# A change to a kernel

A Trainium2 kernel in raw Bass. Each change is traced through the code before it is run; then its result is given, and at the end why.

## The inputs

The reference program's inputs, by name, type and shape:

~~~text
x: float32 [8, 256, 512]
ctx_2048: float32 [8, 256, 512]
L0_xattn_Wq: float32 [512, 512]
L0_xattn_bq: float32 [512]
L0_xattn_Wkv: float32 [512, 1024]
L0_xattn_bkv: float32 [1024]
L0_xattn_Wp: float32 [512, 512]
L0_xattn_bp: float32 [512]
L0_ffn_w_gating: float32 [2, 512, 2048]
L0_ffn_w_linear: float32 [2048, 512]
~~~

## The kernel

This version passes the check below. Parts that the changes do not touch are left out, as marked.

~~~python
import concourse.bass as bass
from concourse import mybir
from contextlib import ExitStack
import math
FP32 = mybir.dt.float32
BF16 = mybir.dt.bfloat16
FP16 = mybir.dt.float16
FP8 = mybir.dt.float8e4
U8 = mybir.dt.uint8
U16 = mybir.dt.uint16
ALU = mybir.AluOpType
ACT = mybir.ActivationFunctionType
AX_X = mybir.AxisListType.X
P = 128
T = 2048
D = 512
H = 16
HD = D // H
NT = T // P
DC = D // P
# ... lines 21 to 29 left out
ROUND = 12582912.0
LN255 = math.log(255.0)
SCALE = float(1.0 / math.sqrt(HD))
# ... lines 33 to 35 left out
def wait(eng, sem, value):
    if isinstance(value, int) and value <= 0:
        return
    eng.wait_ge(sem, value)
def carry(eng, passed):
    eng.sem_inc(passed, 1)
def projections(nc, x2, c2, A_Wq, A_bq, A_Wkv, A_bkv, keep):
    k3T, vint, vsum, vscale, qint, stats, ident, identb = keep
    ctx = ExitStack()
    with ctx:
        sb = lambda name, shape, dt: ctx.enter_context(nc.sbuf_tensor(name, shape, dt))
        pb = lambda name: ctx.enter_context(nc.psum_tensor(name, [P, BANK], FP32))
        sem = lambda name: ctx.enter_context(nc.semaphore(name))
        Wkv = sb("Wkv", [P, DC, 2 * D], FP32)
        Wq = sb("Wq", [P, DC, D], FP32)
        ctx_in = sb("ctx_in", [P, 2, D], FP32)
        x_in = sb("x_in", [P, 2, D], FP32)
        ctxT = sb("ctxT", [P, 2, DC, P], FP32)
        xT = sb("xT", [P, 2, DC, P], FP32)
        bk = sb("bk", [P, D], FP32)
        bv = sb("bv", [P, D], FP32)
        bq = sb("bq", [P, D], FP32)
        kf = sb("kf", [P, H, HD], FP32)
# ... lines 59 to 64 stand in the diff
        std = sb("std", [P, 1], FP32)
        rstd = sb("rstd", [P, 1], FP32)
        kmax = sb("kmax", [P, H], FP32)
        kscale = sb("kscale", [P, H], FP32)
        krecip = sb("krecip", [P, H], FP32)
        qmax = sb("qmax", [P, H], FP32)
        qscale = sb("qscale", [P, H], FP32)
        qrecip = sb("qrecip", [P, H], FP32)
        vm4 = sb("vm4", [P, DC], FP32)
        vr4 = sb("vr4", [P, DC], FP32)
        vdiag = sb("vdiag", [P, DC, P], FP32)
        ones = sb("ones", [P, P], FP32)
        ps_ctxT = pb("ps_ctxT")
        ps_xT = pb("ps_xT")
        ps_k, ps_v, ps_q = pb("ps_k"), pb("ps_v"), pb("ps_q")
        ps_kT = [ctx.enter_context(nc.psum_tensor(f"ps_kT{i}", [P, HB, P], BF16)) for i in range(2)]
        k_cols = k3T[:, :, :].rearrange("p h (c r e) -> p h c r e", r=P, e=2)
        s_wkv, s_wq, s_bias = sem("wkv_in"), sem("wq_in"), sem("biases_in")
        s_ctx = [sem(f"ctx_in{i}") for i in range(2)]
# ... lines 84 to 86 left out
        s_k_ps, s_v_ps, s_q_ps = sem("k_in_psum"), sem("v_in_psum"), sem("q_in_psum")
        s_bn, s_mv, s_rstd, s_xn = sem("bn_done"), sem("mean_var"), sem("rstd_done"), sem("x_normalised")
        s_var, s_std = sem("variance_eps"), sem("std_done")
        s_kf, s_kmax, s_kscale, s_krecip = sem("k_biased"), sem("k_max"), sem("k_scale"), sem("k_recip")
        s_kdiv, s_kround, s_kval = sem("k_divided"), sem("k_rounded"), sem("k_value")
        s_khi, s_krest, s_kmid, s_klo = sem("k_hi"), sem("k_rest"), sem("k_mid"), sem("k_lo")
        s_kT_ps, s_k3T = sem("k_transposed_in_psum"), sem("k_transposed")
        s_vf, s_vmax = sem("v_biased"), sem("v_max")
        s_qf, s_qmax, s_qscale, s_qrecip = sem("q_biased"), sem("q_max"), sem("q_scale"), sem("q_recip")
        s_qdiv, s_qint = sem("q_divided"), sem("q_rounded")
# ... lines 97 to 101 left out
        s_stat, s_qkept, s_passed = sem("q_stats"), sem("q_scale_kept"), sem("passed")
        with nc.Block() as block:
            @block.sync
            def _(sp):
# ... lines 106 to 110 left out
                with sp.Fori(0, NT // 2 - 1) as i:
                    for p in range(2):
# ... lines 113 to 115 left out
                        sp.dma_start(ctx_in[:, p, :], c2[bass.ds((n + 2) * P, P), :]).then_inc(s_ctx[p], 16)
                        sp.wait_ge(s_xT_ps, n + 1)
                        carry(sp, s_passed)
                        sp.dma_start(x_in[:, p, :], x2[bass.ds((n + 2) * P, P), :]).then_inc(s_x[p], 16)
                for p in range(2):
                    sp.wait_ge(s_ctx[p], 16 * (NT // 2))
                    sp.wait_ge(s_x[p], 16 * (NT // 2))
            @block.gpsimd
            def _(pool):
                nc.gpsimd.memset(ident[:, :], 0.0).then_inc(s_ident0, 1)
                pool.wait_ge(s_ident0, 1)
                nc.gpsimd.affine_select(out=ident[:, :], in_=ident[:, :], compare_op=ALU.not_equal, fill=1.0,
                                        base=0, pattern=[[-1, P]], channel_multiplier=1).then_inc(s_ident, 1)
                pool.wait_ge(s_ident, 1)
                nc.gpsimd.tensor_copy(identb[:, :], ident[:, :]).then_inc(s_identb, 1)
                nc.gpsimd.memset(ones[:, :], 1.0).then_inc(s_ones, 1)
            @block.scalar
            def _(act):
                act.dma_start(Wkv[:, :, :], A_Wkv.rearrange("(c p) n -> p c n", p=P)).then_inc(s_wkv, 16)
# ... lines 135 to 147 stand in the diff
                    act.wait_ge(s_ctxT_ps, n + 1)
                    wait(act, s_v_ps, n - 1)
                    nc.scalar.copy(ctxT[:, p, :, :], ps_ctxT[:, :].rearrange("p (c t) -> p c t", c=DC)).then_inc(s_ctxT, 1)
# ... lines 151 to 169 stand in the diff
                pe.wait_ge(s_identb, 1)
                def k_transposes(n, p):
                    pe.wait_ge(s_klo, n + 1)
                    for b in range(2):
                        wait(pe, s_k3T, n * 2 - 1 + b)
                        for h in range(HB):
                            last = nc.tensor.transpose(ps_kT[b][0:PARTS * HD, h, :],
                                                       krep[:, p, b * HB + h, :, :].rearrange("t a d -> t (a d)"), identb[:, :])
                        last.then_inc(s_kT_ps, 1)
                def q_product(n, p):
                    pe.wait_ge(s_xT, n + 1)
                    wait(pe, s_qf, n)
                    for c in range(DC):
                        last = nc.tensor.matmul(ps_q[:, :], xT[:, p, c, :], Wq[:, c, :],
                                                start=(c == 0), stop=(c == DC - 1))
                    last.then_inc(s_q_ps, 1)
                def body(i, n, p):
                    pe.wait_ge(s_ctx[p], 16 * (i + 1))
                    wait(pe, s_ctxT, n)
                    for c in range(DC):
                        last = nc.tensor.transpose(ps_ctxT[:, c * P:(c + 1) * P], ctx_in[:, p, c * P:(c + 1) * P], ident[:, :])
                    last.then_inc(s_ctxT_ps, 1)
                    pe.wait_ge(s_xn, n + 1)
                    wait(pe, s_xT, n)
                    for c in range(DC):
                        last = nc.tensor.transpose(ps_xT[:, c * P:(c + 1) * P], x_in[:, p, c * P:(c + 1) * P], ident[:, :])
                    last.then_inc(s_xT_ps, 1)
# ... lines 197 to 205 stand in the diff
                        last = nc.tensor.matmul(ps_k[:, :], ctxT[:, p, c, :], Wkv[:, c, 0:D],
                                                start=(c == 0), stop=(c == DC - 1))
                    last.then_inc(s_k_ps, 1)
                    wait(pe, s_vf, n)
                    for c in range(DC):
# ... lines 211 to 224 stand in the diff
                pe.wait_ge(s_vdiag, DC)
                pe.wait_ge(s_ones, 1)
                for c in range(DC):
                    last = nc.tensor.matmul(ps_xT[:, c * P:(c + 1) * P], ones[:, :], vdiag[:, c, :], start=True, stop=True)
                last.then_inc(s_vrow, 1)
            @block.vector
            def _(dve):
# ... lines 232 to 259 stand in the diff
                    carry(dve, s_passed)
# ... lines 261 to 283 stand in the diff
                    nc.vector.tensor_tensor(kf[:, :, :], kf[:, :, :], krecip[:, :].unsqueeze(2).broadcast_to([P, H, HD]),
                                            ALU.mult).then_inc(s_kdiv, 1)
                    dve.wait_ge(s_kdiv, n + 1)
                    nc.vector.tensor_scalar(kflat, kflat, ROUND, -ROUND, ALU.add, ALU.add).then_inc(s_kround, 1)
# ... lines 288 to 309 stand in the diff
                dve.wait_ge(s_stat, 2)
                nc.vector.tensor_scalar(stats[:, 0:NT, 1, :], stats[:, 0:NT, 0, :], -1.0, None, ALU.mult).then_inc(s_stat, 1)
                dve.wait_ge(s_vmT, 1)
                nc.vector.tensor_reduce(vm4[:, :], ps_ctxT[:, :].rearrange("p (c t) -> p c t", c=DC),
                                        axis=AX_X, op=ALU.max).then_inc(s_vm4, 1)
                dve.wait_ge(s_vm4, 1)
                nc.vector.tensor_scalar(vscale[:, :], vm4[:, :], 1.0 / 127.0, 1e-8, ALU.mult, ALU.max).then_inc(s_vs, 1)
                dve.wait_ge(s_vs, 1)
                nc.vector.reciprocal(vr4[:, :], vscale[:, :]).then_inc(s_vr, 1)
                dve.wait_ge(s_vr, 1)
                for c in range(DC):
                    nc.vector.tensor_scalar(vdiag[:, c, :], ident[:, :], vr4[:, c:c + 1], None, ALU.mult).then_inc(s_vdiag, 1)
                dve.wait_ge(s_vrow, 1)
                nc.vector.tensor_tensor(Vf[:, :, :], Vf[:, :, :], ps_xT[:, :].unsqueeze(1).broadcast_to([P, NT, D]),
                                        ALU.mult).then_inc(s_vdiv, 1)
                dve.wait_ge(s_vdiv, 1)
                nc.vector.tensor_scalar(vint[:, :, :], Vf[:, :, :], ROUND, -ROUND, ALU.add, ALU.add).then_inc(s_vint, 1)
                dve.wait_ge(s_vint, 1)
                v4 = vint[:, :, :].rearrange("p (b a) d -> p b a d", a=4)
                nc.vector.tensor_tensor(vsum[:, :, :], v4[:, :, 0, :], v4[:, :, 1, :], ALU.add).then_inc(s_vpair, 1)
                dve.wait_ge(s_vpair, 1)
                nc.vector.tensor_tensor(vsum[:, :, :], vsum[:, :, :], v4[:, :, 2, :], ALU.add).then_inc(s_vpair, 1)
                dve.wait_ge(s_vpair, 2)
                nc.vector.tensor_tensor(vsum[:, :, :], vsum[:, :, :], v4[:, :, 3, :], ALU.add).then_inc(s_vsum, 1)
                dve.wait_ge(s_vsum, 1)
def attention(nc, x2, A_Wp, A_bp, A_wg, A_wl, x1_d, wg_d, wl_d, keep, x1_mv):
    k3T, vint, vsum, vscale, qint, stats, ident, identb = keep
    WG = 2 * D * F // P // NT
    WL = F * D // P // NT
# ... lines 339 to 344 left out
    with ctx:
        sb = lambda name, shape, dt: ctx.enter_context(nc.sbuf_tensor(name, shape, dt))
        sem = lambda name: ctx.enter_context(nc.semaphore(name))
        prob = sb("prob", [P, PBUF, T], U8)
        probT = sb("probT", [P, 2, NT, GROUP, P], FP16)
        qrep = sb("qrep", [P, H, PARTS, HD], BF16)
        q3T = sb("q3T", [P, H, P], BF16)
        Wp = sb("Wp", [P, DC, D], FP32)
        bp = sb("bp", [P, D], FP32)
        xres = sb("xres", [P, D], FP32)
        x1 = sb("x1", [P, D], FP32)
        attn = sb("attn", [P, DC, P], FP32)
        attnT = sb("attnT", [P, DC, P], FP32)
        rsum = sb("rsum", [P, H, HD], FP32)
# ... lines 359 to 397 left out
        def tile_loop(eng, body):
            body(0, True)
            with eng.Fori(1, NT) as t:
                body(t, False)
        with nc.Block() as block:
            @block.sync
            def _(sp):
                sp.dma_start(Wp[:, :, :], A_Wp.rearrange("(c p) n -> p c n", p=P)).then_inc(s_Wp, 16)
                sp.dma_start(bp[:, :], A_bp.partition_broadcast(P)).then_inc(s_bp, 16)
                def body(t, first):
                    if not first:
                        sp.wait_ge(s_x1, t)
                        carry(sp, s_passed)
                    sp.dma_start(xres[:, :], x2[bass.ds(t * P, P), :]).then_inc(s_xres, 16)
                tile_loop(sp, body)
            @block.gpsimd
            def _(pool):
                nc.gpsimd.memset(minus[:, :], -1024.0).then_inc(s_const, 1)
                def q_repeat(t):
                    src = qint[:, bass.ds(t * D, D)].rearrange("p (h d) -> p h d", h=H)
                    nc.gpsimd.tensor_copy(qrep[:, :, :, :], src.unsqueeze(2).broadcast_to([P, H, PARTS, HD])).then_inc(s_qrep, 1)
                q_repeat(0)
                pool.wait_ge(s_bp, 16)
                def spread(t):
                    pool.wait_ge(s_rtotal, t * NG + NG)
                    carry(pool, s_passed)
                    nc.gpsimd.tensor_copy(rsum[:, :, :], rtotal[:, :].unsqueeze(2).broadcast_to([P, H, HD])).then_inc(s_rsum, 1)
                    pool.wait_ge(s_xres, 16 * (t + 1))
                    nc.gpsimd.tensor_tensor(xres[:, :], xres[:, :], bp[:, :], ALU.add).then_inc(s_xb, 1)
                def store(t):
                    pool.wait_ge(s_x1, t + 1)
                    pool.dma_start(x1_d[bass.ds(t * P, P), :], x1[:, :]).then_inc(s_x1out, 16)
                    pool.wait_ge(s_x1out, (t + 1) * 16)
                def body(t, first):
                    wait(pool, s_wsum, t)
                    pool.dma_start(w_in[:, 0:WG], wg_flat[bass.ds(t, 1), :, :].rearrange("a p c -> p (a c)")).then_inc(s_win, 16)
                    pool.dma_start(w_in[:, WG:WC], wl_flat[bass.ds(t, 1), :, :].rearrange("a p c -> p (a c)")).then_inc(s_win, 16)
                    pool.wait_ge(s_qT, t * 2 + 2)
                    carry(pool, s_passed)
                    q_repeat(t + 1)
                    if not first:
                        spread(t - 1)
                    pool.wait_ge(s_win, t * 32 + 32)
                    carry(pool, s_passed)
                    nc.gpsimd.tensor_scalar(w_sig[:, :], w_in[:, :], E4M3_SHIFT, 0.0, ALU.mult, ALU.max).then_inc(s_wabs, 1)
                    nc.gpsimd.tensor_scalar(w_neg[:, :], w_in[:, :], -E4M3_SHIFT, 0.0, ALU.mult, ALU.max).then_inc(s_wabs, 1)
                    pool.wait_ge(s_wabs, t * 3 + 2)
                    nc.gpsimd.tensor_tensor(w_sig[:, :], w_sig[:, :], w_neg[:, :], ALU.add).then_inc(s_wabs, 1)
                    pool.wait_ge(s_wabs, t * 3 + 3)
                    carry(pool, s_passed)
                    nc.gpsimd.tensor_scalar(w_sig[:, :], w_sig[:, :], E4M3_LEAST, None, ALU.max).then_inc(s_wsig, 1)
                    pool.wait_ge(s_wsig, t + 1)
                    nc.gpsimd.tensor_tensor(w_in[:, :], w_in[:, :], w_sig[:, :], ALU.add).then_inc(s_wsum, 1)
                    pool.wait_ge(s_wsum, t + 1)
                    wait(pool, s_wout, t * 32)
                    nc.gpsimd.tensor_tensor(w_out[:, :], w_in[:, :], w_sig[:, :], ALU.subtract).then_inc(s_wr, 1)
                    pool.wait_ge(s_wr, t + 1)
                    pool.dma_start(wgd_flat[bass.ds(t, 1), :, :].rearrange("a p c -> p (a c)"), w_out[:, 0:WG]).then_inc(s_wout, 16)
                    pool.dma_start(wld_flat[bass.ds(t, 1), :, :].rearrange("a p c -> p (a c)"), w_out[:, WG:WC]).then_inc(s_wout, 16)
                    if not first:
                        store(t - 1)
                tile_loop(pool, body)
# ... lines 460 to 464 left out
            def _(pe):
                def pv_part(t, g, c):
# ... lines 467 to 470 left out
                    for kb in range(4 * c, 4 * c + 4):
                        for j in range(GROUP):
                            last = nc.tensor.matmul(pm[j * HD:(j + 1) * HD, 0:P],
                                                    vint[:, kb, g * P + j * HD:g * P + (j + 1) * HD],
# ... lines 475 to 493 left out
                def q_transposes(t, b):
                    pe.wait_ge(s_qrep, t + 1)
                    for h in range(HB):
                        last = nc.tensor.transpose(pq[0:PARTS * HD, h, :],
                                                   qrep[:, b * HB + h, :, :].rearrange("t a d -> t (a d)"), identb[:, :])
                    last.then_inc(s_qT, 1)
                def prob_transposes(t, h):
                    pe.wait_ge(s_exp, t * (2 * H) + 2 * (h + 1))
                    wait(pe, s_probT, t * H + h)
# ... lines 503 to 505 left out
                def jobs(h, t, first):
                    if h == 0:
                        if not first:
                            pe.wait_ge(s_attn, t * NG - 1)
                        q_transposes(t, 1)
                    if not first:
# ... lines 512 to 523 left out
                    for g, at in ((0, 6), (1, 10), (2, 14)):
                        if h in (at, at + 1):
                            if h == at and g == 0:
                                if first:
# ... lines 528 to 530 left out
                            if h == at and g == 1:
                                if first:
# ... lines 533 to 542 left out
                def scores(t, h, half, first):
                    if h % HB == 0 and half == 0:
                        pe.wait_ge(s_q3T, t * 2 + h // HB + 1)
                    if half == 0:
                        slot = 0
                        wait(pe, s_copy, t * H + h)
                    else:
                        slot = 1 + h % 2
                        wait(pe, s_exp, t * (2 * H) + 2 * (h - 1))
                    for u in range(2):
                        last = nc.tensor.matmul(ps[:, slot, u * BANK:(u + 1) * BANK], q3T[0:PARTS * HD, h, :],
                                                k3T[0:PARTS * HD, h, half * HALF + u * BANK:half * HALF + (u + 1) * BANK],
                                                start=True, stop=True)
                    last.then_inc(s_scores, 1)
                def body(t, first):
                    scores(t, 0, 0, first)
                    for h in range(H):
                        scores(t, h, 1, first)
                        if h >= 2:
                            prob_transposes(t, h - 2)
                        elif not first:
                            prob_transposes(t - 1, H + h - 2)
                        if h < H - 1:
                            scores(t, h + 1, 0, first)
                        jobs(h, t, first)
# ... lines 568 to 570 left out
                tile_loop(pe, body)
# ... lines 572 to 581 left out
            def _(dve):
                def totals(t, g):
                    hs = slice(g * GROUP, (g + 1) * GROUP)
                    dve.wait_ge(s_exp, t * (2 * H) + 2 * GROUP * (g + 1))
                    if g == 0:
                        wait(dve, s_rsum, t)
                    nc.vector.tensor_tensor(total[:, hs], halves[:, hs, 0], halves[:, hs, 1], ALU.add).then_inc(s_total, 1)
                    dve.wait_ge(s_total, t * NG + g + 1)
                    nc.vector.reciprocal(rtotal[:, hs], total[:, hs]).then_inc(s_rtotal, 1)
                def split_words(t, h):
                    g, j = h // GROUP, h % GROUP
                    dve.wait_ge(s_pT, t * H + h + 1)
                    wait(dve, s_pv, t * NG + g - 1)
# ... lines 595 to 599 left out
                def q_columns(t, b):
                    dve.wait_ge(s_qT, t * 2 + b + 1)
                    nc.vector.tensor_copy(q3T[0:PARTS * HD, b * HB:(b + 1) * HB, :], pq[0:PARTS * HD, :, :]).then_inc(s_q3T, 1)
                def scaled(t, g):
                    dve.wait_ge(s_pv, t * NG + g + 1)
                    if g == 0:
                        wait(dve, s_attnT, t)
                    nc.vector.tensor_scalar(attn[:, g, :], pm[:, 0:P], vscale[:, g:g + 1], None, ALU.mult).then_inc(s_attn, 1)
                def normalise(t):
                    dve.wait_ge(s_R, t + 1)
                    nc.vector.tensor_tensor(attnT[:, :, :], attn[:, :, :], pm[:, :].rearrange("p (c t) -> p c t", c=DC),
                                            ALU.mult).then_inc(s_attnT, 1)
                def residual(t):
                    dve.wait_ge(s_proj, t + 1)
                    dve.wait_ge(s_xb, t + 1)
                    nc.vector.tensor_tensor(x1[:, :], pm[:, :], xres[:, :], ALU.add).then_inc(s_x1, 1)
                    dve.wait_ge(s_x1, t + 1)
                    nc.vector.bn_stats(bn[:, :], x1[:, :]).then_inc(s_bn, 1)
                def moments(t):
                    dve.wait_ge(s_bn, t + 1)
                    carry(dve, s_passed)
                    nc.vector.bn_aggr(mv[:, :], bn[:, :]).then_inc(s_mv, 1)
                    dve.wait_ge(s_mv, t + 1)
                    nc.vector.tensor_copy(x1_mv[:, bass.ds(t, 1), :].rearrange("p a m -> p (a m)"), mv[:, :]).then_inc(s_kept, 1)
                def body(t, first):
                    wait(dve, s_bias, t * H)
                    nc.vector.tensor_copy(qs_dve[:, :, :], stats[:, bass.ds(t, 1), 1:3, :].rearrange("p a s h -> p (a s) h")).then_inc(s_qsd, 1)
                    for h in range(H):
                        dve.wait_ge(s_copy, t * H + h + 1)
                        dve.wait_ge(s_scores, t * (2 * H) + 2 * h + 2)
                        wait(dve, s_bias, t * H + h)
# ... lines 631 to 635 left out
                        wait(dve, s_exp, t * (2 * H) + 2 * (h - 3))
                        nc.vector.tensor_scalar(bias[:, h % 4:h % 4 + 1], running[:, HALF - 1:HALF], qs_dve[:, 1, h:h + 1],
                                                qs_dve[:, 0, h:h + 1], ALU.add, ALU.mult).then_inc(s_bias, 1)
                        if h >= 2:
                            split_words(t, h - 2)
                        elif not first:
# ... lines 642 to 648 left out
                        if not first:
# ... lines 650 to 653 left out
                            if h == 5:
                                normalise(t - 1)
                            if h == 9:
                                residual(t - 1)
                            if h == 10:
                                moments(t - 1)
# ... lines 660 to 662 left out
                tile_loop(dve, body)
# ... lines 664 to 668 left out
                normalise(last)
                residual(last)
                moments(last)
                dve.wait_ge(s_kept, NT)
            @block.scalar
            def _(act):
                def copy_scores(t, h):
                    act.wait_ge(s_scores, t * (2 * H) + 2 * h + 1)
                    wait(act, s_exp, t * (2 * H) + 2 * (h - 2) + 1)
                    nc.scalar.copy(copies[:, h % 2, :], ps[:, 0, :]).then_inc(s_copy, 1)
                def exps(t, h):
                    act.wait_ge(s_bias, t * H + h + 1)
                    wait(act, s_pT, t * H + h - PBUF + 1)
                    if h % GROUP == 0:
                        wait(act, s_total, (t - 1) * NG + h // GROUP + 1)
# ... lines 684 to 690 left out
                def body(t, first):
                    for h in range(H):
                        copy_scores(t, h)
                        if h > 0:
                            exps(t, h - 1)
                        else:
                            if not first:
                                exps(t - 1, H - 1)
                            wait(act, s_exp, t * (2 * H))
                            nc.scalar.copy(qs_act[:, :], stats[:, bass.ds(t, 1), 0, :].rearrange("p a h -> p (a h)")).then_inc(s_qsa, 1)
                            act.wait_ge(s_qsa, t + 1)
                tile_loop(act, body)
                exps(NT - 1, H - 1)
def ffn(nc, x1_d, wg_d, wl_d, out2, x1_mv, identb):
# ... lines 705 to 711 left out
    with ctx:
        sb = lambda name, shape, dt: ctx.enter_context(nc.sbuf_tensor(name, shape, dt))
        pb = lambda name: ctx.enter_context(nc.psum_tensor(name, [P, BANK], FP32))
        sem = lambda name: ctx.enter_context(nc.semaphore(name))
        wg = sb("wg", [P, 2, DC, F], BF16)
        wl = sb("wl", [P, HT, D], BF16)
        yT = sb("yT", [P, DC, T], BF16)
        x1 = sb("x1c", [P, NT, D], FP32)
        std = sb("std2", [P, NT], FP32)
        rstd = sb("rstd2", [P, NT], FP32)
        y8 = sb("y8", [P, 2, D], FP8)
        y16 = sb("y16", [P, 2, D], BF16)
# ... lines 724 to 730 left out
        ob = sb("ob", [P, TT, D], BF16)
        of = sb("of", [P, TT, D], FP32)
# ... lines 733 to 735 left out
        y_ps = [ps_o[i][:, 0:D // 2].bitcast(BF16).rearrange("p (c t) -> p c t", c=DC) for i in range(TT)]
# ... lines 737 to 746 left out
        with nc.Block() as block:
# ... lines 748 to 760 left out
            def _(act):
# ... lines 762 to 770 left out
                for t in range(NT):
                    act.wait_ge(s_yT_ps, t + 1)
                    nc.scalar.copy(yT[:, :, t * P:(t + 1) * P], y_ps[t % 4]).then_inc(s_yT, 1)
                def body(c, first):
                    for h in range(HT):
                        n = c * HT + h
                        b = h % 2
                        act.wait_ge(s_g, n + 1)
                        wait(act, s_gelu, n - 1)
                        nc.scalar.copy(gate[:, b, :], ps_g[b][:, :]).then_inc(s_gate, 1)
                        act.wait_ge(s_gate, n + 1)
                        wait(act, s_prod, n - 1)
                        nc.scalar.activation(gelu[:, b, :], gate[:, b, :], ACT.Gelu_apprx_tanh).then_inc(s_gelu, 1)
                    for a in range(TT):
                        act.wait_ge(s_o, c * TT + a + 1)
                        wait(act, s_of, (c - 1) * TT + a + 1)
                        nc.scalar.copy(ob[:, a, :], ps_o[a][:, :]).then_inc(s_ob, 1)
                body(0, True)
                with act.Fori(1, NC) as c:
                    body(c, False)
            @block.vector
            def _(dve):
                nc.vector.tensor_scalar(x1_mv[:, :, 1], x1_mv[:, :, 1], EPS, None, ALU.add).then_inc(s_var, 1)
                dve.wait_ge(s_std, 1)
                nc.vector.reciprocal(rstd[:, :], std[:, :]).then_inc(s_rstd, 1)
                dve.wait_ge(s_rstd, 1)
                for t in range(NT):
                    if t % TT == 0:
                        dve.wait_ge(s_x1[t // TT], 16)
                    wait(dve, s_y16, t - 1)
                    nc.vector.tensor_scalar(y8[:, t % 2, :], x1[:, t, :], x1_mv[:, t, 0:1], rstd[:, t:t + 1],
                                            ALU.subtract, ALU.mult, saturate=False).then_inc(s_y8, 1)
                    dve.wait_ge(s_y8, t + 1)
                    wait(dve, s_yT_ps, t - 1)
                    nc.vector.tensor_copy(y16[:, t % 2, :], y8[:, t % 2, :]).then_inc(s_y16, 1)
                def body(c, first, par=None):
                    for h in range(HT):
                        n = c * HT + h
                        b = h % 2
                        dve.wait_ge(s_u, n + 1)
                        nc.vector.tensor_copy(up[:, b, :], ps_u[b][:, :]).then_inc(s_up, 1)
                        dve.wait_ge(s_up, n + 1)
                        dve.wait_ge(s_gelu, n + 1)
                        nc.vector.tensor_tensor(act_b[:, b, :], gelu[:, b, :], up[:, b, :], ALU.mult).then_inc(s_prod, 1)
                        dve.wait_ge(s_prod, n + 1)
                        wait(dve, s_hid, n - 1)
                        nc.vector.tensor_scalar(sig[:, b, :], act_b[:, b, :], -E4M3_SHIFT, E4M3_LEAST,
                                                ALU.mult, ALU.max).then_inc(s_sig, 1)
                        dve.wait_ge(s_sig, 2 * n + 1)
                        nc.vector.scalar_tensor_tensor(out=sig[:, b, :], in0=act_b[:, b, :], scalar=E4M3_SHIFT,
                                                       in1=sig[:, b, :], op0=ALU.mult, op1=ALU.max).then_inc(s_sig, 1)
                        dve.wait_ge(s_sig, 2 * n + 2)
                        nc.vector.tensor_tensor(summed[:, b, :], act_b[:, b, :], sig[:, b, :], ALU.add).then_inc(s_sum, 1)
                    for a in range(TT):
                        dve.wait_ge(s_ob, c * TT + a + 1)
                        if a == 0:
                            wait(dve, s_store, c * 16)
                        nc.vector.tensor_tensor(of[:, a, :], ob[:, a, :], x1[:, c * TT + a, :], ALU.add).then_inc(s_of, 1)
                for c in range(NC):
                    body(c, c == 0, c % 2)
            @block.gpsimd
            def _(pool):
                def body(c, first):
                    for h in range(HT):
                        n = c * HT + h
                        pool.wait_ge(s_sum, n + 1)
                        wait(pool, s_lin, n - 3)
                        nc.gpsimd.tensor_tensor(hid[:, h % 4, :], summed[:, h % 2, :], sig[:, h % 2, :], ALU.subtract).then_inc(s_hid, 1)
                body(0, True)
                for c in range(1, NC):
                    body(c, False)
            @block.tensor
            def _(pe):
                def linear(c, h):
                    pe.wait_ge(s_hid, c * HT + h + 1)
                    for a in range(TT):
                        if h == 0:
                            wait(pe, s_ob, (c - 1) * TT + a + 1)
# ... lines 849 to 857 left out
                def body(c, first):
                    for h in range(HT):
                        n = c * HT + h
                        b = h % 2
                        if h % 2 == 0 and c == 0:
                            pe.wait_ge(s_w[h // 2], 48)
                        if h == 0:
                            pe.wait_ge(s_yT, TT * (c + 1))
                        wait(pe, s_gate, n - 1)
                        for k in range(DC):
                            last = nc.tensor.matmul(ps_g[b][:, :], wg[:, 0, k, h * P:(h + 1) * P],
                                                    yT[:, k, c * TC:(c + 1) * TC], start=(k == 0), stop=(k == DC - 1))
                        last.then_inc(s_g, 1)
                        wait(pe, s_up, n - 1)
                        for k in range(DC):
                            last = nc.tensor.matmul(ps_u[b][:, :], wg[:, 1, k, h * P:(h + 1) * P],
                                                    yT[:, k, c * TC:(c + 1) * TC], start=(k == 0), stop=(k == DC - 1))
                        last.then_inc(s_u, 1)
                        if h >= LAG:
                            linear(c, h - LAG)
                    for h in range(HT - LAG, HT):
                        linear(c, h)
                for t in range(NT):
                    pe.wait_ge(s_y16, t + 1)
                    wait(pe, s_yT, t - 3)
# ... lines 883 to 885 left out
                for c in range(NC):
                    body(c, c == 0)
def build(nc, A_x, A_ctx, A_Wq, A_bq, A_Wkv, A_bkv, A_Wp, A_bp, A_wg, A_wl, out):
# ... lines 889 to 891 left out
    x1_d = nc.dram_tensor("x1_scratch", (T, D), FP32, kind="Internal").ap()
    wg_d = nc.dram_tensor("wg_scratch", (2, D, F), BF16, kind="Internal").ap()
    wl_d = nc.dram_tensor("wl_scratch", (F, D), BF16, kind="Internal").ap()
    with nc.sbuf_tensor("x1_mv", [P, NT, 2], FP32) as x1_mv, nc.sbuf_tensor("identb", [P, P], BF16) as identb:
      ctx = ExitStack()
      with ctx:
        sb = lambda name, shape, dt: ctx.enter_context(nc.sbuf_tensor(name, shape, dt))
        keep = (
            sb("k3T", [P, H, T], BF16),
            sb("vint", [P, NT, D], FP16),
            sb("vsum", [P, NT // 4, D], FP16),
            sb("vscale", [P, DC], FP32),
            sb("qint", [P, (NT + 1) * D], BF16),
            sb("stats", [P, NT, 3, H], FP32),
# ... lines 906 to 909 left out
        with nc.Block() as block:
            @block.vector
            def _(dve):
                nc.vector.memset(keep[4][:, NT * D:], 0.0).then_inc(s_pad, 1)
# ... lines 914 to 934 left out
~~~

## The check

Each version is built for the chip and then run in the instruction-level simulator with its race detector on. The run must end, and the outputs must be finite and agree with the reference within bounds. A version can fail by a data race, a semaphore race, a deadlock, NaN or inf, wrong values, a read of memory that it has not written, or a refusal by the build. The simulator fills memory that was never written with NaN and refuses most reads of bytes that still belong to an earlier tile. The race detector takes semaphore waits and drains, with what follows from them, as order. Queue order serves between TensorE's matmuls and transposes, except in the row-tile case below; on another engine it does not order a compute instruction's write after an earlier compute instruction's read, whatever the distance. It also counts as data races, when nothing orders them, two engines on one PSUM bank and 32-partition quadrant, reads included; two matmuls from different row tiles of one tiling mode into one bank and quadrant; and two Pool instructions in which different Q7 cores both read or both write the same 16 partitions, the cores being counted from each operand's start partition. A wait on an engine's compute instruction covers its earlier compute instructions. Most reads of SBUF or PSUM bytes last written under another tensor's name are refused, padding included.

## Change 1, to the kernel above

~~~diff
--- before.py
+++ after.py
@@ -59,6 +59,7 @@
         qf = sb("qf", [P, H, HD], FP32)
         Vf = sb("Vf", [P, NT, D], FP32)
         vmax = sb("vmax", [P, D], FP32)
+        vpair = sb("vpair", [P, D], FP32)
         krep = sb("krep", [P, 2, H, PARTS, HD], BF16)
         bn = sb("bn", [P, 6], FP32)
         mv = sb("mv", [P, 2], FP32)
@@ -135,13 +136,19 @@
                 act.dma_start(bk[:, :], A_bkv[0:D].partition_broadcast(P)).then_inc(s_bias, 16)
                 act.dma_start(bv[:, :], A_bkv[D:2 * D].partition_broadcast(P)).then_inc(s_bias, 16)
                 act.dma_start(bq[:, :], A_bq.partition_broadcast(P)).then_inc(s_bias, 16)
-                def k_columns(i, n, p):
-                    c = i if p == 0 else i - 1
+                def k_columns(c, n, p):
                     for b in range(2):
                         act.wait_ge(s_kT_ps, n * 2 + b + 1)
                         out = k_cols[0:PARTS * HD, b * HB:(b + 1) * HB, bass.ds(c, 1), :, p]
                         nc.scalar.copy(out.rearrange("p h c r -> p h (c r)"), ps_kT[b][0:PARTS * HD, :, :]).then_inc(s_k3T, 1)
+                def k_parts(n, p):
+                    act.wait_ge(s_kval, n + 1)
+                    wait(act, s_kT_ps, (n - 1) * 2)
+                    nc.scalar.copy(krep[:, p, :, 0, :], kf[:, :, :]).then_inc(s_khi, 1)
+                    act.wait_ge(s_krest, n + 1)
+                    nc.scalar.copy(krep[:, p, :, 1, :], kf[:, :, :]).then_inc(s_kmid, 1)
                 def body(i, n, p):
+                    started = not isinstance(n, int)
                     act.wait_ge(s_var, n + 1)
                     wait(act, s_rstd, n)
                     nc.scalar.activation(std[:, :], mv[:, 1:2], ACT.Sqrt).then_inc(s_std, 1)
@@ -151,19 +158,18 @@
                     act.wait_ge(s_xT_ps, n + 1)
                     wait(act, s_q_ps, n - 1)
                     nc.scalar.copy(xT[:, p, :, :], ps_xT[:, :].rearrange("p (c t) -> p c t", c=DC)).then_inc(s_xT, 1)
-                    if not (isinstance(n, int) and n == 0):
-                        k_columns(i, n - 1, 1 - p)
-                    act.wait_ge(s_kval, n + 1)
-                    wait(act, s_kT_ps, (n - 1) * 2)
-                    nc.scalar.copy(krep[:, p, :, 0, :], kf[:, :, :]).then_inc(s_khi, 1)
-                    act.wait_ge(s_krest, n + 1)
-                    nc.scalar.copy(krep[:, p, :, 1, :], kf[:, :, :]).then_inc(s_kmid, 1)
+                    if started:
+                        k_columns(i - 1, n - 2, p)
+                    if started or n > 0:
+                        k_parts(n - 1, 1 - p)
                 for p in range(2):
                     body(0, p, p)
                 with act.Fori(1, NT // 2) as i:
                     for p in range(2):
                         body(i, i * 2 + p, p)
-                k_columns(NT // 2, NT - 1, 1)
+                k_columns(NT // 2 - 1, NT - 2, 0)
+                k_parts(NT - 1, 1)
+                k_columns(NT // 2 - 1, NT - 1, 1)
             @block.tensor
             def _(pe):
                 pe.wait_ge(s_ident, 1)
@@ -197,9 +203,6 @@
                     if isinstance(n, int) and n == 0:
                         pe.wait_ge(s_wq, 16)
                         pe.wait_ge(s_wkv, 16)
-                    else:
-                        q_product(n - 1, 1 - p)
-                        k_transposes(n - 1, 1 - p)
                     pe.wait_ge(s_ctxT, n + 1)
                     wait(pe, s_kf, n)
                     for c in range(DC):
@@ -211,14 +214,16 @@
                         last = nc.tensor.matmul(ps_v[:, :], ctxT[:, p, c, :], Wkv[:, c, D:2 * D],
                                                 start=(c == 0), stop=(c == DC - 1))
                     last.then_inc(s_v_ps, 1)
+                    q_product(n, p)
+                    if not (isinstance(n, int) and n == 0):
+                        k_transposes(n - 1, 1 - p)
                 for p in range(2):
                     body(0, p, p)
                 with pe.Fori(1, NT // 2) as i:
                     for p in range(2):
                         body(i, i * 2 + p, p)
-                q_product(NT - 1, 1)
                 k_transposes(NT - 1, 1)
-                pe.wait_ge(s_vmax, 1)
+                pe.wait_ge(s_vmax, NT - 1)
                 for c in range(DC):
                     last = nc.tensor.transpose(ps_ctxT[:, c * P:(c + 1) * P], vmax[:, c * P:(c + 1) * P], ident[:, :])
                 last.then_inc(s_vmT, 1)
@@ -232,28 +237,9 @@
                 dve.wait_ge(s_bias, 48)
                 nc.vector.tensor_scalar(bq[:, :], bq[:, :], SCALE, None, ALU.mult).then_inc(s_bq, 1)
                 dve.wait_ge(s_bq, 1)
-                def q_quantise(n, p):
-                    qflat = qf[:, :, :].rearrange("p h d -> p (h d)")
-                    dve.wait_ge(s_q_ps, n + 1)
-                    nc.vector.scalar_tensor_tensor(out=qflat, in0=ps_q[:, :], scalar=SCALE, in1=bq[:, :],
-                                                   op0=ALU.mult, op1=ALU.add).then_inc(s_qf, 1)
-                    dve.wait_ge(s_qf, n + 1)
-                    nc.vector.tensor_reduce(qmax[:, :], qf[:, :, :], axis=AX_X, op=ALU.max,
-                                            apply_absolute_value=True).then_inc(s_qmax, 1)
-                    dve.wait_ge(s_qmax, n + 1)
-                    nc.vector.tensor_scalar(qscale[:, :], qmax[:, :], 1.0 / 127.0, 1e-8, ALU.mult, ALU.max).then_inc(s_qscale, 1)
-                    dve.wait_ge(s_qscale, n + 1)
-                    nc.vector.reciprocal(qrecip[:, :], qscale[:, :]).then_inc(s_qrecip, 1)
-                    nc.vector.tensor_copy(stats[:, bass.ds(n, 1), 0, :].rearrange("p a h -> p (a h)"), qscale[:, :]).then_inc(s_qkept, 1)
-                    dve.wait_ge(s_qrecip, n + 1)
-                    nc.vector.tensor_tensor(qf[:, :, :], qf[:, :, :], qrecip[:, :].unsqueeze(2).broadcast_to([P, H, HD]),
-                                            ALU.mult).then_inc(s_qdiv, 1)
-                    dve.wait_ge(s_qdiv, n + 1)
-                    nc.vector.tensor_scalar(qint[:, bass.ds(n * D, D)], qflat, ROUND, -ROUND,
-                                            ALU.add, ALU.add).then_inc(s_qint, 1)
-                    dve.wait_ge(s_qint, n + 1)
-                    dve.wait_ge(s_qkept, n + 1)
-                def body(i, n, p):
+                kflat = kf[:, :, :].rearrange("p h d -> p (h d)")
+                qflat = qf[:, :, :].rearrange("p h d -> p (h d)")
+                def moments(i, n, p):
                     dve.wait_ge(s_x[p], 16 * (i + 1))
                     nc.vector.bn_stats(bn[:, :], x_in[:, p, :]).then_inc(s_bn, 1)
                     dve.wait_ge(s_bn, n + 1)
@@ -261,23 +247,28 @@
                     nc.vector.bn_aggr(mv[:, :], bn[:, :]).then_inc(s_mv, 1)
                     dve.wait_ge(s_mv, n + 1)
                     nc.vector.tensor_scalar(mv[:, 1:2], mv[:, 1:2], EPS, None, ALU.add).then_inc(s_var, 1)
+                def normalise(n, p):
                     dve.wait_ge(s_std, n + 1)
                     nc.vector.reciprocal(rstd[:, :], std[:, :]).then_inc(s_rstd, 1)
                     dve.wait_ge(s_rstd, n + 1)
                     nc.vector.tensor_scalar(x_in[:, p, :], x_in[:, p, :], mv[:, 0:1], rstd[:, :],
                                             ALU.subtract, ALU.mult).then_inc(s_xn, 1)
-                    dve.wait_ge(s_xn, n + 1)
-                    if not (isinstance(n, int) and n == 0):
-                        q_quantise(n - 1, 1 - p)
-                    kflat = kf[:, :, :].rearrange("p h d -> p (h d)")
+                def k_biased(n):
                     dve.wait_ge(s_k_ps, n + 1)
                     wait(dve, s_klo, n)
                     nc.vector.tensor_tensor(kflat, ps_k[:, :], bk[:, :], ALU.add).then_inc(s_kf, 1)
+                def quantise(n, p):
                     dve.wait_ge(s_kf, n + 1)
                     nc.vector.tensor_reduce(kmax[:, :], kf[:, :, :], axis=AX_X, op=ALU.max,
                                             apply_absolute_value=True).then_inc(s_kmax, 1)
+                    dve.wait_ge(s_v_ps, n + 1)
+                    nc.vector.tensor_tensor(Vf[:, bass.ds(n, 1), :].rearrange("p a d -> p (a d)"), ps_v[:, :],
+                                            bv[:, :], ALU.add).then_inc(s_vf, 1)
                     dve.wait_ge(s_kmax, n + 1)
                     nc.vector.tensor_scalar(kscale[:, :], kmax[:, :], 1.0 / 127.0, 1e-8, ALU.mult, ALU.max).then_inc(s_kscale, 1)
+                    dve.wait_ge(s_q_ps, n + 1)
+                    nc.vector.scalar_tensor_tensor(out=qflat, in0=ps_q[:, :], scalar=SCALE, in1=bq[:, :],
+                                                   op0=ALU.mult, op1=ALU.add).then_inc(s_qf, 1)
                     dve.wait_ge(s_kscale, n + 1)
                     nc.vector.reciprocal(krecip[:, :], kscale[:, :]).then_inc(s_krecip, 1)
                     dve.wait_ge(s_krecip, n + 1)
@@ -288,22 +279,53 @@
                     dve.wait_ge(s_kround, n + 1)
                     nc.vector.tensor_tensor(kf[:, :, :], kf[:, :, :], kscale[:, :].unsqueeze(2).broadcast_to([P, H, HD]),
                                             ALU.mult).then_inc(s_kval, 1)
-                    dve.wait_ge(s_v_ps, n + 1)
-                    nc.vector.tensor_tensor(Vf[:, bass.ds(n, 1), :].rearrange("p a d -> p (a d)"), ps_v[:, :],
-                                            bv[:, :], ALU.add).then_inc(s_vf, 1)
+                    dve.wait_ge(s_qf, n + 1)
+                    nc.vector.tensor_reduce(qmax[:, :], qf[:, :, :], axis=AX_X, op=ALU.max,
+                                            apply_absolute_value=True).then_inc(s_qmax, 1)
+                    dve.wait_ge(s_qmax, n + 1)
+                    nc.vector.tensor_scalar(qscale[:, :], qmax[:, :], 1.0 / 127.0, 1e-8, ALU.mult, ALU.max).then_inc(s_qscale, 1)
                     dve.wait_ge(s_khi, n + 1)
                     nc.vector.tensor_tensor(kf[:, :, :], kf[:, :, :], krep[:, p, :, 0, :], ALU.subtract).then_inc(s_krest, 1)
+                    dve.wait_ge(s_qscale, n + 1)
+                    nc.vector.reciprocal(qrecip[:, :], qscale[:, :]).then_inc(s_qrecip, 1)
+                    nc.vector.tensor_copy(stats[:, bass.ds(n, 1), 0, :].rearrange("p a h -> p (a h)"), qscale[:, :]).then_inc(s_qkept, 1)
+                    dve.wait_ge(s_qrecip, n + 1)
+                    nc.vector.tensor_tensor(qf[:, :, :], qf[:, :, :], qrecip[:, :].unsqueeze(2).broadcast_to([P, H, HD]),
+                                            ALU.mult).then_inc(s_qdiv, 1)
                     dve.wait_ge(s_kmid, n + 1)
                     nc.vector.tensor_tensor(krep[:, p, :, 2, :], kf[:, :, :], krep[:, p, :, 1, :], ALU.subtract).then_inc(s_klo, 1)
+                    dve.wait_ge(s_qdiv, n + 1)
+                    nc.vector.tensor_scalar(qint[:, bass.ds(n * D, D)], qflat, ROUND, -ROUND,
+                                            ALU.add, ALU.add).then_inc(s_qint, 1)
+                    dve.wait_ge(s_qint, n + 1)
+                    dve.wait_ge(s_qkept, n + 1)
+                def v_largest(i):
+                    first = isinstance(i, int) and i == 0
+                    dve.wait_ge(s_vf, 2 * i + 2)
+                    pair = Vf[:, bass.ds(2 * i, 2), :].rearrange("p n d -> p d n")
+                    nc.vector.tensor_reduce(vmax[:, :] if first else vpair[:, :], pair, axis=AX_X, op=ALU.max,
+                                            apply_absolute_value=True).then_inc(s_vmax, 1)
+                    if not first:
+                        dve.wait_ge(s_vmax, 2 * i)
+                        nc.vector.tensor_tensor(vmax[:, :], vmax[:, :], vpair[:, :], ALU.max).then_inc(s_vmax, 1)
+                def body(i, n, p):
+                    started = not (isinstance(n, int) and n == 0)
+                    moments(i, n, p)
+                    if started:
+                        k_biased(n - 1)
+                    normalise(n, p)
+                    if started:
+                        quantise(n - 1, 1 - p)
+                    if p == 0 and started:
+                        v_largest(i - 1)
                 for p in range(2):
                     body(0, p, p)
                 with dve.Fori(1, NT // 2) as i:
                     for p in range(2):
                         body(i, i * 2 + p, p)
-                dve.wait_ge(s_vf, NT)
-                nc.vector.tensor_reduce(vmax[:, :], Vf[:, :, :].rearrange("p n d -> p d n"), axis=AX_X, op=ALU.max,
-                                        apply_absolute_value=True).then_inc(s_vmax, 1)
-                q_quantise(NT - 1, 1)
+                k_biased(NT - 1)
+                quantise(NT - 1, 1)
+                v_largest(NT // 2 - 1)
                 nc.vector.reciprocal(stats[:, 0:NT, 1, :], stats[:, 0:NT, 0, :]).then_inc(s_stat, 1)
                 dve.wait_ge(s_stat, 1)
                 nc.vector.tensor_scalar(stats[:, 0:NT, 2, :], stats[:, 0:NT, 1, :], -LN255, None, ALU.mult).then_inc(s_stat, 1)
~~~

### Trace

1. The hunks in order.
- SBUF list: adds `vpair`, [P, D] FP32, 2 KiB per partition.
- ScalarE: `k_columns` takes the pair index `c` directly. `k_parts` is split out and runs one tile late, and `k_columns` runs two tiles late. Touches `krep`, `kf`, `k_cols`, `ps_kT`, `s_kval`, `s_khi`, `s_krest`, `s_kmid`, `s_kT_ps`, `s_k3T`.
- TensorE: `q_product(n, p)` moves to the end of its own body and `k_transposes(n - 1)` follows it. The tail wait becomes `pe.wait_ge(s_vmax, NT - 1)`.
- VectorE: split into `moments`, `k_biased`, `normalise`, `quantise`, with the k, v and q chains interleaved. The wait on `s_xn` goes.
- VectorE: one reduction over all of `Vf` becomes `v_largest`, a running maximum in `vmax` through `vpair`, counted on `s_vmax`.

2. ScalarE indices. At i=1, p=0 (n=2), `k_columns(i - 1, n - 2, p)` is c=0, tile 0, slot 0. At n=3 it is c=0, tile 1, slot 1. The middle trip n=8 is c=3, tile 6. The tail gives c=7 for tiles 14 and 15. Tile = 2c + p every time, so the destinations are right.

3. Does the new lag deadlock? ScalarE body n waits for `s_xT_ps` n+1, which TensorE reaches after the `k_transposes(n-2)` that closes its body n-1. Those need `s_klo` n-1 from `quantise(n-2)`, which VectorE runs in body n-1. That needs `s_khi` and `s_kmid` n-1 from ScalarE's `k_parts(n-2)`, also in body n-1. With n=2: `k_parts(0)` runs in ScalarE body 1, `quantise(0)` in VectorE body 1, `k_transposes(0)` at the end of TensorE body 1. The chain goes backward in n, so no cycle appears. In TensorE body n, `wait(pe, s_kf, n)` is met by `k_biased(n-1)`, which precedes `normalise(n)`, and `wait(pe, s_vf, n)` by `quantise(n-1)`, which needs only `s_q_ps` and `s_v_ps` equal to n, from TensorE body n-1.

4. Buffers with the lag. `k_parts` for tile m writes `krep` slot m%2 after `wait(act, s_kT_ps, (m - 1) * 2)`. For m=3 the value is 4, so tiles 0 and 1 are transposed, and slot 1 is free. VectorE's write to part 2 follows `s_kmid`, which carries that order. TensorE's write of `ps_kT[b]` for tile 1 waits for `s_k3T` 1+b, which `k_columns` of tile 0 supplies in ScalarE body 2, while `k_transposes(1)` closes TensorE body 2. For `kf`, `wait(dve, s_klo, n)` stands before each new tile. These close.

5. Without the `s_xn` wait, can `bn_aggr` of tile 1 overwrite `mv` while `normalise(0)` still reads it? No `quantise` lies between them. The printed `dve.wait_ge(s_bn, n + 1)` at n=1 waits for `bn_stats` of tile 1, which follows the normalising instruction on VectorE. A wait on an engine's compute instruction covers its earlier compute instructions, so `mv` and `rstd` are both safe.

6. The small buffers in `quantise`. `kmax`, `kscale`, `krecip`, `qmax`, `qscale` and `qrecip` each have their reader waited for before the next tile's write: for `qscale` by `s_qrecip` and `s_qkept`, and for `qf` by `s_qint`. `kscale`'s last reader is the `s_kval` product, covered when `s_khi` is met. Each producer is also waited for before its consumer (`s_kf`, `s_kmax`, `s_kscale`, `s_qf`, `s_qmax`, `s_qscale`, `s_qdiv`). Nothing is open here.

7. `v_largest`, first calls. The Python loop runs `body(0, 0, 0)` and `body(0, 1, 1)`. The guard is `if p == 0 and started`. The first has started False, the second has p=1, so neither calls it. The next caller is `dve.Fori(1, NT // 2)`, where `i` is a loop value and not a Python int; the same code depends on that in `started = not isinstance(n, int)`. So the call that covers tiles 0 and 1 is `v_largest(i - 1)` with a loop expression. Is `first = isinstance(i, int) and i == 0` ever true? The only int call is the tail's `v_largest(NT // 2 - 1)`, with 7. Hence `first` is False in every call.

8. Consequence for the waits. The intended count is one increment from the first pair and two from each later pair: 2i-1 before pair i, 2i after its reduction, 15 at the end. That is the plan behind `dve.wait_ge(s_vmax, 2 * i)` and `NT - 1`. With `first` never true, each pair adds two.
- Pair 0: the reduction writes `vpair`, then the wait is for 0, met at once, and `tensor_tensor` reads `vpair`.
- Pair 3: the count is 6 before its reduction, and the wait is for 6, already met.
- Pair 7: the count is 14 before, and the wait is for 14.
So no call waits for its own reduction. The two are adjacent VectorE instructions, and the Trainium skill's VectorE page says the drain between them does not make a same-engine read after write safe: without a semaphore the reader can see stale data. That is an unordered write and read of `vpair`, on every schedule.

9. Consequence for the contents. `tensor_tensor(vmax, vmax, vpair, max)` of pair 0 reads `vmax`. The only plain writer of `vmax` was the `first` branch, which is never emitted, and no other printed line initialises it. The bytes are never-written NaN. This read occurs in the same instruction as the race of step 8.

10. The tail. The total is 16, and TensorE waits for 15, which the last reduction reaches. The final `tensor_tensor` into `vmax` is not covered when the transposes read `vmax`, so a second race stands there, later in the run.

11. Operand legality of the new lines: `pair` is a [P, D, 2] view of `Vf` reduced over its last axis into [P, D], all in SBUF, FP32, from partition 0. Nothing is refused there. `vpair` adds 2 KiB; the total cannot be formed from the printed lines.

12. Weighing. The lagged k and q schedule holds together. The fault is that `first` is tested against a loop value, so the seeding branch is dead. The first `tensor_tensor` of `v_largest` then both reads `vpair` unordered behind the reduction and reads an uninitialised `vmax`. Both are certain, at the same instruction. The race detector judges the access by order, whatever the values, so a data race on `vpair` is the likelier first report, with NaN from `vmax` close behind.

Verdict before the run: it fails with a data race (chance of passing: 3 in 100).

### Result

The version read memory that it had not written, or went out of bounds.

~~~text
RuntimeError: Attempt to read data for sbuf tensor vmax (id: 27) accessed memory that's uninitialized
~~~

## Trying a fix

Steps 7 and 9 found it: the uninitialized `vmax` in the message is read by pair 0's `tensor_tensor`, since `first` never holds. Making trip 1 a Python trip revives the seeding branch and makes the planned counts, `2 * i` and `NT - 1`, right, curing steps 8 and 10 too.

~~~diff
--- before.py
+++ after.py
@@ -321,5 +321,7 @@
                 for p in range(2):
                     body(0, p, p)
-                with dve.Fori(1, NT // 2) as i:
+                for p in range(2):
+                    body(1, 2 + p, p)
+                with dve.Fori(2, NT // 2) as i:
                     for p in range(2):
                         body(i, i * 2 + p, p)
~~~

`body(1, 2, 0)` now calls `v_largest(0)` with an int, so pair 0 reduces into `vmax` with one increment. Pair i starts at 2i-1, its reduction brings 2i, and the end is 15, so both waits cover what they name. `vpair` is rewritten only after later VectorE waits. The tiles visited stay 0 to 15. The risk is a race elsewhere in the lagged k and q schedule that the early stop hid; the recount shows none. Chance of passing: 84 in 100.

The patched version passed the check.

The run confirms that the Python trip revives the seeding branch and that the planned counts then pass; it was not run on a chip. The patch cures the fault and keeps the running maximum, the lagged chains and every wait of the change. It gives up one loop trip on VectorE, emitted as straight code instead. No run tested a hunk alone, so the lagged schedule is shown only as part of the whole. No other printed test of this kind needs mending.

## Why change 1 failed

The deciding rule is the check's: a VectorE read of SBUF memory that the version has not written fails, whatever value would come back. Before the change, one `tensor_reduce` over all of `Vf` wrote the whole of `vmax` before anything read it, so no seed was needed.

A chip could be harmed too, by the code: stale bytes larger than the true maximum would set a wrong v scale (not run).

The trace in hindsight. Step 12 went wrong. Steps 7 and 9 had reached the reported cause, but step 12 put the `vpair` race first: "The race detector judges the access by order, whatever the values, so a data race on `vpair` is the likelier first report". How the detector ranks against the check on unwritten bytes was assumed, with both faults in one instruction. Step 12 also expected the unwritten `vmax` to show as NaN "close behind", though the check names a read of unwritten memory as a failure of its own, so the read itself was enough to fail. Step 3 has a slip: `quantise(n-1)` does not need "only `s_q_ps` and `s_v_ps` equal to n", since it also waits for `s_khi` and `s_kmid` equal to n, from ScalarE's `k_parts(n-1)`. Those waits come after its increment of `s_vf`, so `wait(pe, s_vf, n)` is still met.

The counts of steps 8 and 10 hold for the failing version. The races that they name follow from the code, but no run reported either. The patched version has neither: with the first pair adding one, `2 * i` is reached only by pair i's own reduction and `NT - 1` only by the last maximum.

To carry over. When a whole reduction becomes a running one whose first trip seeds the accumulator, check that the seeding branch is emitted, for a Python test such as `isinstance(i, int)` is false for the value of a `Fori` over several trips, as here. Where one instruction both reads unwritten bytes and lacks a wait, do not rank the race first without a stated reason.
